# A change to a kernel

A Trainium2 kernel in raw Bass. Each change is traced through the code before it is run; then its result is given, and at the end why.

## The inputs

From the reference program:

~~~python
kernel_name = 'mk_early_fusion_d2_tok_img768_r4_3fa488'
~~~

The reference program's inputs, by name, type and shape:

~~~text
x: float32 [16, 1, 224, 224]
txt: float32 [16, 128, 192]
L0_tok_W: float32 [192, 256]
L0_attn_W_A: float32 [192, 12]
L0_attn_W_V: float32 [192, 192]
L0_attn_W_proj: float32 [192, 192]
L0_attn_b_proj: float32 [192]
L0_ffn_in_weight: float32 [768, 192]
L0_ffn_in_bias: float32 [768]
L0_ffn_out_weight: float32 [768, 192]
L1_attn_sc_token: float32 [1, 196, 192]
L1_attn_W_qkv: float32 [192, 576]
L1_attn_W_proj: float32 [192, 192]
L1_attn_b_proj: float32 [192]
L1_ffn_w_router: float32 [4, 192]
L1_ffn_gamma1: float32 [192]
L1_ffn_beta1: float32 [192]
L1_ffn_w1: float32 [1344, 192]
L1_ffn_b1: float32 [1344]
L1_ffn_w2: float32 [384, 960]
L1_ffn_b2: float32 [384]
~~~

## The kernel

This version passes the check below. Parts that the changes do not touch are left out, as marked.

~~~python
import numpy as np
import concourse.bass as bass
from concourse import mybir
from contextlib import ExitStack
B = 16
IMG, TXT, SC = 196, 128, 196
N = IMG + TXT
C = 192
P, T = 108, 3
KC = 96
KP = 128
H, D = 12, 16
# ... lines 13 to 24 left out
SCALE = float(D) ** -0.5
Q_PARTS = (0, 0, 0, 1, 1, 2)
K_PARTS = (0, 1, 2, 0, 1, 0)
GROUPS = 3
# ... lines 29 to 31 left out
ORDER_1 = (
# ... lines 33 to 35 left out
    "t2_1 m s p s a m m m s hid0 norm den hid1 spread0 m hid2 hid3 hid4 hid5 m m s proj4_0.0 m proj4_0.1 m proj4_1 s m out_0.0 s ln4_0 ln4_1 s out_0.1 out_0.2 out_0.3 spread1 r a ln4_2 p hab out_1.0 ln4_3 pack2 out_1.1",
# ... lines 37 to 48 left out
OFF_1 = {"den": -1, "recip": -1, "spread": -1, "norm": -1, "proj4": -1, "ln4": -1, "hx": -1, "t4": -1, "t5": -1,
# ... lines 50 to 53 left out
ORDER_2 = (
    "a m m m v_0.0 s m den m s m pack2 v_0.1 m m s scale0 v_1.0 m scale1",
# ... lines 56 to 64 left out
OFF_2 = {"den": -1, "recip": -1, "spread": -1, "norm": -1, "fin": -1, "end": -1, "v": 0, "out": 0, "pack2": 0,
# ... lines 66 to 68 left out
def has(i, lo, hi):
    return not isinstance(i, int) or lo <= i <= hi
# ... lines 71 to 78 left out
    def __init__(self, sem, per, primed=1, first=0):
        self.sem, self.per, self.primed, self.first, self.passed = sem, per, primed, first, 0
    def at(self, i, n):
        return (i + self.primed) * self.per + n
class Ring:
    def __init__(self, name, banks, uses, signal, first):
        self.banks, self.nb, self.side, self.shared = banks, banks.shape[1], 0, ()
        self.start = {use: u for u, (use, _) in enumerate(uses)}
# ... lines 87 to 93 left out
    def skip(self, eng, who, i, use):
        u = self.start[use]
        if who == "pe":
            for v in range(u - self.nb, u):
                self.emptied_at(eng, i if v >= 0 else i - 1, v % len(self.uses))
            eng.wait_ge(self.full.sem, self.full.at(i, u))
            eng.sem_inc(self.full.sem, 1)
        elif self.uses[u] == who:
            s = self.free[who]
            eng.wait_ge(s.sem, s.at(i, self.uses[:u].count(who)))
            eng.sem_inc(s.sem, 1)
    def emptied_at(self, eng, i, u):
        s = self.free[self.uses[u]]
        eng.wait_ge(s.sem, s.at(i, self.uses[:u + 1].count(self.uses[u])))
    def filled(self, eng, i, use):
        eng.wait_ge(self.full.sem, self.full.at(i, self.start[use] + 1))
    def emptied(self, eng, i, use):
        self.emptied_at(eng, i, self.start[use])
    def bank(self, eng, i, use):
        u = self.start[use]
        if self.sharing(i):
            self.emptied_at(eng, i if u else i - 1, u - 1 if u else len(self.uses) - 1)
            return self.banks[:, self.side, :]
        if u >= self.nb:
            self.emptied_at(eng, i, u - self.nb)
        else:
# ... lines 120 to 122 left out
            self.emptied_at(eng, i - 1, p)
        return self.banks[:, u % self.nb, :]
    def at(self, i, use):
        return self.banks[:, self.side if self.sharing(i) else self.start[use] % self.nb, :]
    def sharing(self, i):
        return isinstance(i, int) and i in self.shared
    def all_emptied(self, eng, i, n):
        for e, s in self.free.items():
            eng.wait_ge(s.sem, s.at(i, self.uses[:n].count(e)))
class Attention:
    def __init__(self, name, kt, rows, halves, values, order, offsets, lin, mps, signal, first):
# ... lines 134 to 137 left out
        self.units = GROUPS * self.per
# ... lines 139 to 142 left out
        for slot, words in enumerate(order):
            q = (slot // kt + 1) % GROUPS
            if slot % kt == 0:
                m = 0
            for word in words.split():
                step, _, part = word.partition(".")
                offset = offsets.get(step, offsets.get(base(step)))
                if self.begin is None and offset is not None and has(first + offset, 0, B - 1):
# ... lines 151 to 154 left out
                elif word == "a":
                    self.items.append(("a", (sums - 1) % (GROUPS * kt), 0))
# ... lines 157 to 175 left out
        self.mps = Ring(name + "_mps", mps, mps_uses, signal, first)
        self.end = max(n for n, x in enumerate(self.items) if self.live(x, B)) + 1
        self.lin_end = sum(kind == "step" and what in self.lin.start and not part for kind, what, part in self.items[:self.end])
        self.lin.passed(lin_passed)
        self.mps.passed(mps_passed)
# ... lines 181 to 183 left out
        self.copied = signal(name + "_copied", GROUPS)
# ... lines 185 to 188 left out
        self.normed = signal(name + "_normed", 1)
        self.maxed = signal(name + "_maxed", GROUPS)
        self.rows_in = signal(name + "_rows_in", 16 * GROUPS)
# ... lines 192 to 195 left out
        self.pack_in = [signal(f"{name}_pack_in{q}", 64) for q in range(GROUPS)]
    def live(self, item, i):
# ... lines 198 to 202 left out
        return has({"s": i, "a": i - (what == GROUPS * self.kt - 1)}.get(kind, i + (what == 0 or kind == "m" and what[0] == 0)), 0, B - 1)
    def prob(self, n):
# ... lines 205 to 207 left out
        v = n - q * (self.single is not None) - NP
# ... lines 209 to 211 left out
def build(nc, A):
# ... lines 213 to 215 left out
    with ctx:
        def sb(name, shape, dt=fp32):
            return ctx.enter_context(nc.sbuf_tensor(name, shape, dt))
        primed = []
        def signal(name, per=1, prime=1, first=0):
            s = Signal(ctx.enter_context(nc.semaphore(name)), per, prime - first, first)
            if per and prime:
                primed.append(s)
            return s
        w_tok = sb("w_tok", [128, 2, C])
        w_a = sb("w_a", [KP, 2, H])
# ... lines 227 to 232 left out
        w_p1 = sb("w_p1", [128, GROUPS, C])
# ... lines 234 to 237 left out
        w_2 = sb("w_2", [128, FT, C])
        w_2a = sb("w_2a", [128, GROUPS, C])
        b_2 = sb("b_2", [P, 2, C])
        ident = sb("ident", [128, 128])
        identb = sb("identb", [128, 128], bf16)
        dft = sb("dft", [KP, T, 2, 2, FW])
        idft = sb("idft", [KP, 2, 2, N // 2])
        cum = sb("cum", [B * E, B * E])
        cum8 = sb("cum8", [B * E, B * 8])
        dsm = sb("dsm", [P, 36])
        drec = sb("drec", [P, 36])
        bc = sb("bc", [128, GROUPS, N])
        pT = sb("pT", [128, 2, IMG])
        hin = sb("hin", [P, T, C])
        h = sb("h", [P, T, C])
        xn1 = sb("xn1", [P, T, C])
        xn2 = sb("xn2", [P, T, C])
        xn3 = sb("xn3", [P, T, C])
        st = sb("st", [P, T, 6])
        mean = [sb(f"mean{n}", [P, T, 2]) for n in range(4)]
        root = [sb(f"root{n}", [P, 2, T]) for n in range(4)]
        vars4 = sb("vars4", [P, 4, 2, T])
        minus_half = sb("minus_half", [P, 2, T])
        xT1 = sb("xT1", [KP, 2, N])
        xT2 = sb("xT2", [KP, 2, N])
        xS = sb("xS", [KP, 2, NK1])
        nmz = sb("nmz", [H, 1])
        zsum = sb("zsum", [H, 1])
        zrec = sb("zrec", [H, 1])
        zexp = sb("zexp", [H, N])
        vz = sb("vz", [KP, T, C + H])
        vf = sb("vf", [FW, 2, 2, C + H])
        ta = sb("ta", [FW, 2, C])
        of = sb("of", [KP, 2, 2, C])
# ... lines 272 to 276 left out
        qpack = sb("qpack", [KP, H, N], bf16)
        kpack = sb("kpack", [KP, H, NK1P], bf16)
        v1 = sb("v1", [KP, KT1 - 1, H, 32])
        v1s = sb("v1s", [128, GROUPS, 4, 32])
        v2 = sb("v2", [KP, KT2, H, 32])
# ... lines 282 to 287 left out
        prob = sb("prob", [128, NP + GROUPS, N])
        av = sb("av", [128, GROUPS, N])
# ... lines 290 to 314 left out
        hxb = sb("hxb", [P, T, C])
        fin = sb("fin", [P, T, C])
        lin = ctx.enter_context(nc.psum_tensor("lin", [128, 2, 512], fp32))
        mps = ctx.enter_context(nc.psum_tensor("mps", [128, 3, 512], fp32))
        sps = ctx.enter_context(nc.psum_tensor("sps", [128, 2, 512], fp32))
# ... lines 320 to 324 left out
        hx_d = dram("hx_d", (B, P, T, C))
        y_d = dram("y_d", (B, KP, 2, N))
        pr_d = dram("pr_d", (B * E, N))
        cnt_d = dram("cnt_d", (B, E, N))
        gm_d = dram("gm_d", (P, T, B * 8))
        rec_d = dram("rec_d", (4, GROUPS * N))
        one = Attention("own_shared", KT1, TK1, 2, v1, ORDER_1, OFF_1, lin, mps, signal, -2)
        two = Attention("own", KT2, TK2, 1, v2, ORDER_2, OFF_2, lin, mps, signal, -1)
        front, moe = one.lin, two.lin
# ... lines 334 to 342 stand in the diff
                if has(i, 0, B - 1):
                    quad(att, i, what)
            elif kind == "a":
                j = i - 1 if what == GROUPS * att.kt - 1 else i
                if has(j, 0, B - 1):
                    sums(att, j, i, what)
            elif kind == "m":
                if has(att.batch(i, what[0]), 0, B - 1):
                    maxima(att, i, *what)
                else:
                    att.mps.skip(eng, who, i, ("m",) + what)
            elif kind == "r":
                if has(att.batch(i, what), 0, B - 1):
                    rows(att, i, what)
                else:
                    att.mps.skip(eng, who, i, ("r", what))
            elif kind == "p":
                if isinstance(i, int) and i in PICKED[att is two]:
                    step("p", 0, 0, "p", None, i)
            elif what == "shared":
                if isinstance(i, int) and i == -1:
                    step(what, 0, 0, what, None, i)
            else:
# ... lines 366 to 368 left out
                elif what in att.lin.start and not part:
                    att.lin.skip(eng, who, i, what)
        def iteration(eng, who, i, att, quad, sums, maxima, rows, step):
            for n, entry in enumerate(att.items):
                first, last = (isinstance(i, int) and i == k for k in (att.first_pass, B))
                if not (first and n < att.begin or last and n >= att.end):
                    item(eng, who, i, att, quad, sums, maxima, rows, step, entry)
        def woven(i):
            def held(entry):
# ... lines 378 to 380 left out
                return kind == "a" and what == two.kt - 1 and not any(x[1] == "proj4_1" for x in passed)
            passed, order = [], []
            rest = [(n, x) for n, x in enumerate(two.items) if i == B or n >= two.begin]
            for n, x in enumerate(one.items):
# ... lines 385 to 388 left out
                while rest and (0.025 + 1.144 * rest[0][0] / len(two.items)) * len(one.items) <= n and not held(rest[0][1]):
                    order.append((two, rest.pop(0)[1]))
            return order + [(two, x) for _, x in rest]
        def turn(eng, run_one, run_two, start=None):
            for i in (B - 1, B):
                if start:
                    start()
                for att, entry in woven(i):
                    if att is one:
# ... lines 398 to 400 left out
        def first_loop(eng, run, after):
# ... lines 402 to 404 left out
            with eng.Fori(1, PICKED[0][0]) as i:
# ... lines 406 to 410 left out
        def second_loop(eng, run, after):
# ... lines 412 to 414 left out
            with eng.Fori(PICKED[1][-1] + 1, B - 2) as i:
                run(i)
            for i in range(B - 2, B + 1):
                run(i)
        def nothing(*_):
            pass
        def comes_first(att, j):
            return att is two and isinstance(j, int) and j == 0
        loads_tok, loads_first, loads, setup_dve, setup_pe, setup_act, setup_pool, sc_first, sc_rest, sc_mid, sc_pieces, sc_scr, sc_pack = (
# ... lines 424 to 429 stand in the diff
        ln2_done = signal("ln2_done")
        ln3_done = signal("ln3_done")
        ln4_done = signal("ln4_done", 2)
        spread_known = [signal(f"ln{n + 1}_spread") for n in range(4)]
        root_known = [signal(f"ln{n + 1}_root") for n in range(4)]
        vars_known = [signal(f"ln{n + 1}_vars", 2 if n == 3 else 1) for n in range(4)]
        nmz_ready = signal("nmz_ready")
        zs_ready = signal("zs_ready")
# ... lines 438 to 459 left out
        TOKENS = [(w_tok, A["w_tok"]), (ident, A["ident"])]
        FIRST = [(w_a, A["w_a"]), (w_v0, A["w_v0"]), (dft, A["dft"]),
                 (idft, A["idft"]), (w_p0, A["w_p0"])]
        LOADS = [
            (w_in, A["w_in"]), (b_in, A["b_in"]), (w_qkv, A["w_qkv"]), (w_out, A["w_out"]),
            (w_r, A["w_r"]), (gamma, A["gamma"]), (beta, A["beta"]), (w_p1, A["w_p1"]), (w_1, A["w_1"]),
            (cum, A["cum"]), (cum8, A["cum8"])]
# ... lines 467 to 473 left out
        def _(sp):
# ... lines 475 to 480 left out
            sp.dma_start(xS[0:KC, :, N:NK1], A["sc"]).then_inc(loads.sem, 16)
            for dst, src in LOADS[4:]:
                sp.dma_start(dst.ap(), src).then_inc(loads.sem, 16)
            sp.dma_start(w_2[:, :, :], A["w_2"][:, 0]).then_inc(loads.sem, 16)
            sp.dma_start(w_2s, A["w_2"][:, 1]).then_inc(loads.sem, 16)
            sp.dma_start(w_2a[:, :, :], A["w_2a"][0]).then_inc(loads.sem, 16)
            sp.dma_start(w_2as, A["w_2a"][1]).then_inc(loads.sem, 16)
            sp.dma_start(b_2[:, :, :], A["b_2"].partition_broadcast(P)).then_inc(loads.sem, 16)
            def shared_keys():
# ... lines 490 to 495 left out
                for r, s in enumerate(K_PARTS):
                    sp.dma_start(kpack[r * D:(r + 1) * D, :, N:NK1],
                                 scr_k[s, :, 0:SC].rearrange("(d h) n -> d h n", d=D)).then_inc(sc_pack.sem, 16)
                sp.wait_ge(sc_pack.sem, 16 * 6)
            def to_dram(att, j):
# ... lines 501 to 503 left out
                def queries(m, p1, r, n):
                    sp.dma_start(scr_q[r:r + n, 128 * m:128 * m + p1, :].rearrange("s p n -> p s n"),
                                 piece[0:p1, m, Q_PARTS[r]:Q_PARTS[r] + 1, :].broadcast_to([p1, n, N])).then_inc(att.scr_in.sem, 16)
# ... lines 507 to 519 left out
            def pack(att, j, q):
                sp.wait_ge(att.scr_in.sem, att.scr_in.at(j, 128))
                sp.sem_inc(gate_sp.sem)
                sp.wait_ge(att.exped.sem, att.exped.at(j - 1, att.per * (q + 1)))
                if comes_first(att, j):
                    sp.wait_ge(one.exped.sem, one.exped.at(B - 1, one.per * (q + 1)))
                sp.dma_start(qpack[0:6 * D, 4 * q:4 * q + 4, 0:N],
                             scr_q.rearrange("s (d h) n -> (s d) h n", d=D)[:, 4 * q:4 * q + 4, :]).then_inc(att.pack_in[q].sem, 16)
                for r, n in ((0, 3), (3, 2), (5, 1)):
                    sp.dma_start(kpack[r * D:(r + n) * D, 4 * q:4 * q + 4, 0:N],
# ... lines 530 to 535 stand in the diff
                    if comes_first(att, j):
                        sp.wait_ge(one.inverted.sem, one.inverted.at(B - 1, 1))
                    sp.dma_start(dsm[:, :], av[D:128:32, :, :]).then_inc(att.den_in.sem, 16)
                elif k == 0:
                    sp.wait_ge(att.inverted.sem, att.inverted.at(j, 1))
                    sp.wait_ge(att.bc_in.sem, att.bc_in.at(j - 1, 64))
                    if comes_first(att, j):
                        sp.wait_ge(one.bc_in.sem, one.bc_in.at(B - 1, 64))
                    sp.dma_start(rec_d.rearrange("h (c e) -> (h c) e", e=36), drec[:, :]).then_inc(att.rec_out.sem, 16)
                else:
                    sp.wait_ge(att.rec_out.sem, att.rec_out.at(j, 16))
                    sp.wait_ge(att.normed.sem, att.normed.at(j - 1, 1))
                    if comes_first(att, j):
                        sp.wait_ge(one.normed.sem, one.normed.at(B - 1, 1))
                    for hd in range(4):
                        n = 32 if hd == 0 and att is one else D
                        sp.dma_start(bc[32 * hd:32 * hd + n, :, :], rec_d[hd].partition_broadcast(n)).then_inc(att.bc_in.sem, 16)
            def first_step(name, k, c, what, j, i):
# ... lines 554 to 557 left out
                elif name in ("den", "spread"):
# ... lines 559 to 596 left out
            def second_step(name, k, c, what, j, i):
# ... lines 598 to 601 left out
                elif name == "todram":
                    to_dram(two, j)
                elif name in ("den", "spread"):
                    denominators(two, name, k, j)
                elif name == "pack":
                    pack(two, j, k)
                elif name == "end":
                    sp.wait_ge(fin_ready.sem, fin_ready.at(j, 1))
                    sp.dma_start(A["out"][j].rearrange("(t p) c -> p t c", p=P), fin[:, :, :]).then_inc(stored.sem, 16)
# ... lines 611 to 615 left out
            first_loop(sp, lambda i: iteration(sp, "sp", i, one, *none, first_step),
                       {PICKED[0][0] - 1: lambda: fetch_picks(0), PICKED[0][-1]: begin_second})
            turn(sp, lambda i, x: item(sp, "sp", i, one, *none, first_step, x), lambda i, x: item(sp, "sp", i, two, *none, second_step, x))
            fetch_picks(1)
            second_loop(sp, lambda i: iteration(sp, "sp", i, two, *none, second_step), {PICKED[1][-1]: lambda: store_picks(1)})
            sp.wait_ge(stored.sem, stored.at(B - 1, 16))
        @block.gpsimd
        def _(pool):
            def load_x(j):
# ... lines 625 to 631 stand in the diff
                    *((v1s[32 * hd:32 * hd + LAST1, :, hd, D:D + 1], 1.0) for hd in range(4)), (kpack[0:KC, :, NK1:NK1P], 0.0),
                    (kpack[6 * D:6 * D + 3, :, 0:NK1], 1.0), (yA[KC:KC + 1, :, :], 1.0), (bc[:, :, :], 1.0))
            def memsets(sets, done):
                for n, (x, value) in enumerate(sets):
                    if n + done:
                        pool.wait_ge(setup_pool.sem, n + done)
                    nc.gpsimd.memset(x, value).then_inc(setup_pool.sem, 1)
                pool.wait_ge(setup_pool.sem, done + len(sets))
            memsets(FEW, 0)
            assert len(FEW) + len(REST) == MEMSETS_POOL
            def shared_pieces():
                for m, p in enumerate(SCK):
# ... lines 644 to 666 left out
            def reciprocal_roots(n, j):
# ... lines 668 to 670 left out
                if n == 3:
                    nc.gpsimd.tensor_scalar(vars4[:, n, 1], mean[n][:, :, 1], 1.0 + EPS5, EPS4 * EPS5, ALU.mult,
# ... lines 673 to 677 left out
            def first_step(name, k, c, what, j, i):
# ... lines 679 to 681 left out
                elif name in ("ln1", "ln2", "ln3", "ln4"):
                    if k == 1:
                        reciprocal_roots(number(name) - 1, j)
                        if name == "ln1" and isinstance(i, int) and i == -2:
# ... lines 686 to 688 left out
                elif name == "xload":
# ... lines 690 to 693 left out
                    load_x(j)
# ... lines 695 to 700 left out
            def second_step(name, k, c, what, j, i):
                if name == "qk":
                    parts(two, moe, j, i, k)
                elif name == "hold":
                    moe.emptied(pool, i - 1, "out_1")
                    if comes_first(two, j):
                        pool.wait_ge(hab_ready.sem, hab_ready.at(B - 1, 16))
                    pool.wait_ge(fin_ready.sem, fin_ready.at(j - 1, 1))
                    pool.sem_inc(gate_pool.sem)
                    nc.gpsimd.tensor_copy(acc2[:, :, :], acc[:, :, :]).then_inc(held.sem, 1)
            none = (nothing,) * 4
# ... lines 712 to 720 stand in the diff
                for m, p in enumerate(SCK):
                    act.wait_ge(setup_pe.sem, m + 1)
                    nc.scalar.copy(piece[0:p, m, 0, 0:SC], mps[0:p, m, 0:SC]).then_inc(sc_first.sem, 1)
                act.wait_ge(setup_pool.sem, MEMSETS_POOL)
                act.wait_ge(setup_pe.sem, 3)
                nc.scalar.copy(v1[:, KT1 - 2, :, 0:D], sps[:, 0, 0:C].rearrange("p (h d) -> p h d", d=D)).then_inc(setup_act.sem, 1)
                act.wait_ge(setup_pe.sem, 4)
                for hd in range(4):
                    p = slice(32 * hd, 32 * hd + LAST1)
                    done = nc.scalar.copy(v1s[p, :, hd, 0:D], sps[p, 1, 0:C].rearrange("p (q h d) -> p q h d", h=4, d=D)[:, :, hd, :])
# ... lines 731 to 738 left out
            def first_parts(att, ring, j, i, what, m):
                ring.filled(act, i, what)
                if att is one and isinstance(j, int) and j == 0:
# ... lines 742 to 746 left out
            def values(att, ring, j, i, what, k):
# ... lines 748 to 751 left out
                for s in range(2 - k):
                    done = nc.scalar.copy(att.values[0:att.rows, 2 * k + s, :, 0:D],
                                          tiles2(ring.at(i, what))[0:att.rows, s, :].rearrange("p (h d) -> p h d", d=D))
                done.then_inc(ring.free["act"].sem, 1)
            def by_two(ring, i, what, k, dst):
                tiles = slice(0, 2) if k == 0 else slice(2, 3)
                ring.filled(act, i, what)
                nc.scalar.copy(dst[0:P, tiles, 0:C], tiles2(ring.at(i, what))[0:P, 0:2 - k]).then_inc(ring.free["act"].sem, 1)
            def first_step(name, k, c, what, j, i):
                if name == "shared":
                    shared_keys()
                    return
                if c != one.parts[what] - 1:
# ... lines 765 to 771 stand in the diff
                elif name == "t1":
                    transposed(front, i, what, xT1, k)
                elif name == "t2":
                    transposed(front, i, what, xT2, k)
                elif name == "t3":
                    transposed(front, i, what, xS, k)
                elif name == "t4":
                    transposed(front, i, what, xTa, k)
                elif name == "inv":
# ... lines 781 to 783 left out
                elif name == "zv":
                    act.wait_ge(nmz_ready.sem, nmz_ready.at(j, 1))
                    nc.scalar.activation(zexp[:, :], front.at(i, "zv")[0:H, 0:N], ACT.Exp, bias=nmz[:, 0:1],
# ... lines 787 to 789 left out
                elif name == "dft":
                    front.filled(act, i, what)
                    nc.scalar.copy(vf[:, k, :, :], front.at(i, what)[0:FW].rearrange("p (f c) -> p f c", f=2)[:, :, 0:C + H]
# ... lines 793 to 807 left out
            def second_step(name, k, c, what, j, i):
                if c != two.parts[what] - 1:
                    return
                if name == "hid":
                    moe.filled(act, i, "out_1")
                    if comes_first(two, j):
                        front.filled(act, B - 2, "out_1")
                    hidden(moe, i, what, k, False)
                elif name == "qk":
                    first_parts(two, moe, j, i, what, k)
                elif name == "v":
                    values(two, moe, j, i, what, k)
            def quad(att, i, n):
                if att is one and isinstance(i, int) and i == 0 and n == 0:
# ... lines 822 to 828 left out
                nc.scalar.activation(prob[0:rows, slot, :], sps[0:rows, n % 2, 0:N], ACT.Exp,
                                     scale=SCALE).then_inc(att.exped.sem, 1)
            def sums(att, j, i, slot):
                if slot % att.kt == att.kt - 1:
                    q = slot // att.kt
                    act.wait_ge(att.summed.sem, att.summed.at(j, att.per * (q + 1)))
                    if q == 0 and att is one:
                        att.lin.emptied(act, i, "proj4_1")
                    elif q == 0:
                        act.wait_ge(att.normed.sem, att.normed.at(i - 1, 1))
                        if comes_first(att, j):
                            front.emptied(act, B, "proj4_1")
                    nc.scalar.copy(av[:, q, :], aps[:, 0:N]).then_inc(att.copied.sem, 1)
            def rows(att, i, q):
                att.mps.filled(act, i, ("r", q))
                act.wait_ge(att.rows_in.sem, att.rows_in.at(att.batch(i, q), 16 * q))
                if q == 0 and comes_first(att, att.batch(i, q)):
                    act.wait_ge(one.rows_in.sem, one.rows_in.at(B - 1, 16 * GROUPS))
                nc.scalar.copy(mT[:, :], att.mps.at(i, ("r", q))[0:12, 0:N // 2].bitcast(bf16)).then_inc(att.mps.free["act"].sem, 1)
                att.mps.emptied(act, i, ("r", q))
                act.dma_start(qpack[6 * D:6 * D + 3, 4 * q:4 * q + 4, :], mT[:, :]).then_inc(att.rows_in.sem, 16)
            first_loop(act, lambda i: iteration(act, "act", i, one, quad, sums, nothing, rows, first_step),
                       {-2: lambda: act.wait_ge(loads.sem, 16 * NLOAD)})
            turn(act, lambda i, x: item(act, "act", i, one, quad, sums, nothing, rows, first_step, x),
                 lambda i, x: item(act, "act", i, two, quad, sums, nothing, rows, second_step, x))
            second_loop(act, lambda i: iteration(act, "act", i, two, quad, sums, nothing, rows, second_step), {})
        @block.vector
        def _(dve):
            for x in (xT1[KC:KP, :, :], vz[KC:KP, :, :], xT2[KC:KP, :, :], qpack[KC:KP, :, :], cntb[:, :, :],
# ... lines 858 to 860 left out
            def shared_keys():
                dve.wait_ge(loads_tok.sem, 16 * len(TOKENS))
                nc.vector.tensor_copy(identb[:, :], ident[:, :]).then_inc(setup_dve.sem, 1)
                for m, p in enumerate(SCK):
                    dve.wait_ge(sc_first.sem, m + 1)
                    nc.vector.tensor_tensor(rest[0:p, m, 0:SC], mps[0:p, m, 0:SC], piece[0:p, m, 0, 0:SC],
# ... lines 867 to 883 left out
            def normalised(src, dst, n, scales):
                for t in range(T):
                    done = nc.vector.tensor_scalar(dst[:, t, :], src[:, t, :], mean[n][:, t, 0:1], scales[:, t:t + 1],
                                                   ALU.subtract, ALU.mult)
# ... lines 888 to 901 left out
            def rests(att, ring, j, i, what, m):
                ring.filled(dve, i, what)
                dve.wait_ge(att.first.sem, att.first.at(j, m + 1))
                if att is one and isinstance(j, int) and j == 0:
                    dve.wait_ge(sc_pieces.sem, 2)
                if comes_first(att, j):
                    dve.wait_ge(one.third.sem, one.third.at(B - 1, 3))
                dve.wait_ge(att.third.sem, att.third.at(j - 1, m + 1))
# ... lines 910 to 921 stand in the diff
                done.then_inc(att.normed.sem, 1)
            turns = [0, 0]
            def pick(k):
                half = slice(HALF * k, HALF * (k + 1))
                at, turns[k] = turns[k], turns[k] + 1
                if at == 0:
                    dve.wait_ge(picks_in.sem, 16 * (k + 1))
                    nc.vector.memset(work[half, N:], 2.0)
# ... lines 930 to 937 left out
            def first_step(name, k, c, what, j, i):
                free = front.free["dve"].sem
                if name == "shared":
                    shared_keys()
                    return
                if c != one.parts[what] - 1:
                    return
                if name == "p":
                    pick(0)
# ... lines 947 to 953 stand in the diff
                        front.emptied(dve, i, "proj_1")
                    layernorm(k, j, 1, h, xn2, ln2_done)
                elif name == "ln3":
                    if k == 0:
                        front.emptied(dve, i, "out_1")
                    layernorm(k, j, 2, h, xn3, ln3_done)
                elif name == "zv":
                    front.filled(dve, i, "zv")
                    nc.vector.tensor_reduce(nmz[:, 0:1], front.at(i, "zv")[0:H, 0:N], AX.X, ALU.max,
                                            negate=True).then_inc(nmz_ready.sem, 1)
                elif name == "zs":
                    front.emptied(dve, i, "zv")
                    link(nc.vector.reciprocal(zrec[:, :], zsum[:, :]))
                    nc.vector.tensor_scalar(zexp[:, :], zexp[:, :], zrec[:, 0:1], 1.0 / N, ALU.mult,
                                            ALU.mult).then_inc(zs_ready.sem, 1)
                elif name == "zt":
                    front.filled(dve, i, "zt")
                    nc.vector.tensor_copy(vz[0:P, :, C:C + H], front.at(i, "zt")[0:P, 0:T * H]
                                          .rearrange("p (t h) -> p t h", t=T)).then_inc(free, 1)
                elif name == "of":
                    front.emptied(dve, i, "dft_1")
                    def times(dst, part, other):
                        return nc.vector.tensor_tensor(
                            dst.rearrange("p f (h d) -> p f h d", d=D),
                            vf[:, part, :, 0:C].rearrange("p f (h d) -> p f h d", d=D),
                            vf[:, other, :, C:C + H].rearrange("p f (h a) -> p f h a", a=1).broadcast_to([FW, 2, H, D]),
                            ALU.mult)
# ... lines 981 to 992 left out
                elif name == "proj":
                    if k == 0:
                        dve.wait_ge(hc_ready.sem, hc_ready.at(j - 1, 16))
                    residual(front, i, what, k, h, hin)
# ... lines 997 to 1002 left out
                elif name == "norm":
                    normalise(one, j, [(av[:, :, :], 0, 3)])
# ... lines 1005 to 1030 left out
                elif name == "prob":
                    dve.wait_ge(pe_ready.sem, pe_ready.at(j, 1))
                    link(nc.vector.tensor_reduce(lmx[:, :], pr[:, :, :], AX.X, ALU.add))
                    link(nc.vector.reciprocal(nta[:, :], lmx[:, :]))
                    for t in range(T):
                        done = nc.vector.tensor_scalar(pr[:, t, :], pr[:, t, :], nta[:, t:t + 1], None, ALU.mult)
# ... lines 1037 to 1041 left out
            def counts_out(k):
# ... lines 1043 to 1047 left out
                nc.vector.tensor_tensor(gateall[half, :], selall[half, :], pall[half, :], ALU.mult).then_inc(picked.sem, 1)
# ... lines 1049 to 1053 left out
            def maxima(att, i, q, n):
                use = ("m", q, n)
                att.mps.filled(dve, i, use)
                bank = att.mps.at(i, use)[0:P]
# ... lines 1058 to 1062 left out
                nc.vector.tensor_reduce(dst, src, AX.X, ALU.max, negate=True).then_inc(att.mps.free["dve"].sem, 1)
                if n != att.mu - 1:
                    return
                att.mps.emptied(dve, i, use)
# ... lines 1067 to 1076 left out
            def second_step(name, k, c, what, j, i):
                if c != two.parts[what] - 1:
# ... lines 1079 to 1081 left out
                elif name == "scale":
                    dve.wait_ge(moe_in.sem, moe_in.at(j, 96))
                    moe.filled(dve, i, "v_1")
                    nc.vector.tensor_tensor(yT[:, k, :], yB[:, k, :], cntb[:, k, :], ALU.mult).then_inc(yT_ready.sem, 1)
                elif name == "qk":
                    rests(two, moe, j, i, what, k)
# ... lines 1088 to 1094 left out
                elif name == "norm":
                    moe.filled(dve, i - 1, "fin_1")
                    normalise(two, j, [(xT1[:, :, :], 0, 2), (xT2[:, 0:1, :], 2, 3)])
                elif name == "recip":
                    invert(two, j)
# ... lines 1100 to 1102 left out
                elif name == "end":
# ... lines 1104 to 1106 left out
                    link(nc.vector.tensor_tensor(
                        fin[:, :, :].rearrange("p t (k c) -> p (t k) c", k=8), acc2[:, :, :].rearrange("p t (k c) -> p (t k) c", k=8),
                        gm8[:, :, :].rearrange("p t (k a) -> p (t k) a", a=1).broadcast_to([P, T * 8, C // 8]), ALU.mult))
# ... lines 1110 to 1113 left out
            def run_two(i):
                restart()
                iteration(dve, "dve", i, two, nothing, nothing, maxima, nothing, second_step)
            first_loop(dve, run_one, {PICKED[0][-1]: lambda: counts_out(0)})
            turn(dve, lambda i, x: item(dve, "dve", i, one, nothing, nothing, maxima, nothing, first_step, x),
                 lambda i, x: item(dve, "dve", i, two, nothing, nothing, maxima, nothing, second_step, x), restart)
            second_loop(dve, run_two, {PICKED[1][-1]: lambda: counts_out(1)})
        @block.tensor
        def _(pe):
            mm = nc.tensor.matmul
# ... lines 1124 to 1129 left out
            def shared_keys():
                for m, p in enumerate(SCK):
                    for k in range(2):
                        done = mm(mps[0:p, m, 0:SC], w_qkv[:, k, C + m * 128:C + m * 128 + p], xS[:, k, N:NK1],
                                  start=k == 0, stop=k == 1)
                    done.then_inc(setup_pe.sem, 1)
                for k in range(2):
                    done = mm(sps[0:TK1, 0, 0:C], xS[:, k, (KT1 - 2) * TK1:(KT1 - 1) * TK1], w_qkv[:, k, 2 * C:],
                              start=k == 0, stop=k == 1)
                done.then_inc(setup_pe.sem, 1)
                for hd in range(4):
                    for k in range(2):
                        done = mm(sps[32 * hd:32 * hd + LAST1, 1, 0:C], xS[:, k, (KT1 - 1) * TK1:NK1], w_qkv[:, k, 2 * C:],
# ... lines 1143 to 1149 left out
            def transposes(ring, i, what, k, src):
                b = ring.bank(pe, i, what)
                for t in range(T):
                    done = nc.tensor.transpose(b[0:KC, t * P:(t + 1) * P],
                                               src[:, t, k * KC:(k + 1) * KC], ident[0:P, 0:P])
                done.then_inc(ring.full.sem, 1)
            def by_token(ring, i, what, t, acts, weights, rows, last):
                b = ring.bank(pe, i, what) if t % 2 == 0 else ring.at(i, what)
                for k, (x, w) in enumerate(zip(acts, weights)):
                    done = mm(tiles2(b)[0:rows, t % 2, :], x[:, t * rows:(t + 1) * rows], w,
# ... lines 1160 to 1162 left out
            def by_token_half(ring, i, what, t, half, acts, weights, last):
                b = ring.bank(pe, i, what) if t % 2 == 0 and half == 0 else ring.at(i, what)
                for k in range(3 * half, 3 * half + 3):
                    done = mm(tiles2(b)[0:P, t % 2, :], acts[k][:, t * P:(t + 1) * P], weights[k],
# ... lines 1167 to 1169 left out
            def by_channel(ring, i, what, m, x, w, c0, size):
                b = ring.bank(pe, i, what)
                c = c0 + m * size
                for k in range(2):
                    done = mm(b[0:size, 0:N], w[:, k, c:c + size], x[:, k, 0:N], start=k == 0, stop=k == 1)
                done.then_inc(ring.full.sem, 1)
            def quad(att, i, n):
# ... lines 1177 to 1180 left out
                if n == 0 and att is one and isinstance(i, int) and i == 0:
# ... lines 1182 to 1187 left out
                if r == att.single:
                    for hd in range(4):
                        done = mm(sps[32 * hd:32 * hd + 32, n % 2, 0:N], kpack[:, 4 * q + hd, k * att.rows:NK1P],
# ... lines 1191 to 1193 left out
                mm(sps[0:rows, n % 2, 0:N], kpack[:, 4 * q + hd, k * att.rows:k * att.rows + rows],
                   qpack[:, 4 * q + hd, :], start=True, stop=True).then_inc(att.scored.sem, 1)
            def sums(att, j, i, slot):
# ... lines 1197 to 1200 left out
                if k == 0:
                    pe.wait_ge(att.copied.sem, att.copied.at(j, q))
                    if q == 0 and comes_first(att, j):
                        pe.wait_ge(one.copied.sem, one.copied.at(B - 1, GROUPS))
                n0 = att.per * q + 4 * k
                if 4 * k == att.single:
                    pe.wait_ge(att.exped.sem, att.exped.at(j, n0 + 1))
                    mm(aps[:, 0:N], v1s[:, q].rearrange("p h d -> p (h d)"), prob[:, att.prob(n0)[0], :],
                       start=False, stop=True).then_inc(att.summed.sem, 1)
                    return
                for hd in range(4):
                    n = n0 + hd
                    pe.wait_ge(att.exped.sem, att.exped.at(j, n + 1))
                    mm(aps[32 * hd:32 * hd + 32, 0:N], att.values[:, k, 4 * q + hd, :], prob[:, att.prob(n)[0], :],
                       start=k == 0, stop=k == kt - 1 and att.single is None).then_inc(att.summed.sem, 1)
            def maxima(att, i, q, n):
                use = ("m", q, n)
                if n == 0:
                    if att is one and isinstance(i, int) and i == -1:
                        shared_in()
                    if q == 0 and comes_first(att, att.batch(i, q)):
                        last = one.mps.start[("r", 2)]
                        for v in range(last - 2, last + 1):
                            one.mps.emptied_at(pe, B - 1, v)
                    pe.wait_ge(att.pack_in[q].sem, att.pack_in[q].at(att.batch(i, q), 64))
                bank = att.mps.bank(pe, i, use)
# ... lines 1227 to 1230 left out
                for s, (hd, t) in enumerate(divmod(u, T) for u in units):
                    done = mm(bank[0:P, s * SC:s * SC + k1 - k0], qpack[0:6 * D, 4 * q + hd, t * P:(t + 1) * P],
                              kpack[0:6 * D, 4 * q + hd, k0:k1], start=True, stop=True)
                done.then_inc(att.mps.full.sem, 1)
            def rows(att, i, q):
                bank = att.mps.bank(pe, i, ("r", q))
# ... lines 1237 to 1240 left out
                                               mp[:, t].rearrange("p s h -> p (s h)"), identb[0:P, 0:P])
                done.then_inc(att.mps.full.sem, 1)
            def pair(x, w, c0=0):
                return [x[:, k, :] for k in range(2)], [w[:, k, c0:] for k in range(2)]
            def first_step(name, k, c, what, j, i):
                if name == "shared":
                    shared_keys()
                    return
# ... lines 1249 to 1255 stand in the diff
                        done = mm(tiles2(b)[0:n, c, :], pT[:, f, c * P:c * P + n], w_tok[:, f, :],
                                  start=f == 0, stop=f == 1)
                    if last:
                        done.then_inc(front.full.sem, 1)
                elif name == "t1":
                    pe.wait_ge(ln1_done.sem, ln1_done.at(j, 1))
                    transposes(front, i, what, k, xn1)
                elif name == "zv":
                    if isinstance(i, int) and i == -2:
# ... lines 1265 to 1267 left out
                    for f in range(2):
                        done = mm(b[0:H, 0:N], w_a[:, f, :], xT1[:, f, :], start=f == 0, stop=f == 1)
                    done.then_inc(front.full.sem, 1)
                elif name == "val":
                    front.emptied(pe, i, "t1_1")
                    by_token(front, i, what, 2 * k + c, *pair(xT1, w_v0), P, last)
                elif name == "zt":
# ... lines 1275 to 1277 left out
                    for t in range(T):
                        done = nc.tensor.transpose(b[0:P, t * H:(t + 1) * H], zexp[:, t * P:(t + 1) * P], ident[0:H, 0:H])
                    done.then_inc(front.full.sem, 1)
                elif name == "dft":
# ... lines 1282 to 1284 left out
                    for t in range(T):
                        done = mm(b[0:FW, 256 * c:256 * c + C + H], dft[:, t, k, c, :], vz[:, t, :],
# ... lines 1287 to 1289 left out
                elif name == "inv":
                    pe.wait_ge(of_ready.sem, of_ready.at(j, 1))
                    b = front.bank(pe, i, what) if c == 0 else front.at(i, what)
                    for n in range(2):
                        done = mm(b[0:KC, 256 * c:256 * c + N // 2], of[:, n, c, k * KC:(k + 1) * KC], idft[:, n, c, :],
# ... lines 1295 to 1303 left out
                elif name == "hid":
                    front.emptied(pe, i, "t2_1")
                    by_channel(front, i, what, k, xT2, w_in, 0, 128)
# ... lines 1307 to 1319 left out
                elif name == "proj4":
                    pe.wait_ge(one.normed.sem, one.normed.at(j, 1))
                    by_token(front, i, what, 2 * k + c, nav1,
                             [w_p1[:, q, :] for q in range(GROUPS)], P, last)
# ... lines 1324 to 1326 left out
                elif name == "log":
                    front.emptied(pe, i, "t4_1")
                    b = front.bank(pe, i, what)
                    for t in range(T):
                        for f in range(2):
                            done = mm(b[0:P, t * E:(t + 1) * E], xTa[:, f, t * P:(t + 1) * P], w_r[:, f, :],
                                      start=f == 0, stop=f == 1)
                    done.then_inc(front.full.sem, 1)
                elif name == "prt":
                    b = front.bank(pe, i, what)
                    pe.wait_ge(pr_ready.sem, pr_ready.at(j, 1))
                    for t in range(T):
                        done = nc.tensor.transpose(b[0:E, t * P:(t + 1) * P], pr[:, t, :], ident[0:P, 0:P])
                    done.then_inc(front.full.sem, 1)
                elif name == "t5":
# ... lines 1342 to 1347 stand in the diff
                    by_channel(moe, i, what, k, yT, w_1, FH, 128)
                elif name == "hid":
                    pe.wait_ge(yT_ready.sem, yT_ready.at(j, 2))
                    by_channel(moe, i, what, k, yT, w_1, 0, 128)
                elif name == "v":
                    pe.wait_ge(yT_ready.sem, yT_ready.at(j, 2))
                    by_token(moe, i, what, 2 * k + c, *pair(yT, w_1, FH + 2 * C), P, last)
                elif name == "out":
                    moe.emptied(pe, i - 1, f"hid{FT - 1}")
                    by_token_half(moe, i, what, 2 * k + c // 2, c % 2, [g[:, f, :] for f in range(FT)],
                                  [w_2[:, f, :] for f in range(FT)], last)
                elif name == "fin":
                    pe.wait_ge(two.normed.sem, two.normed.at(j, 1))
                    by_token(moe, i, what, 2 * k + c, nav2,
                             [w_2a[:, q, :] for q in range(GROUPS)], P, last)
            def pick_products(k):
                (moe if k else front).all_emptied(pe, PICKED[k][-1], None)
                pe.wait_ge(picked.sem, 4 * k + 1)
                mm(lin[0:B * E, 0, 0:N], cum[:, :], selall[:, :], start=True, stop=True).then_inc(pick_sums.sem, 1)
                pe.wait_ge(picked.sem, 4 * k + 2)
                for t in range(T):
                    done = mm(lin[0:P, 1, t * B * 8:(t + 1) * B * 8], gateall[:, t * P:(t + 1) * P], cum8[:, :], start=True, stop=True)
# ... lines 1370 to 1374 left out
            turn(pe, lambda i, x: item(pe, "pe", i, one, quad, sums, maxima, rows, first_step, x),
                 lambda i, x: item(pe, "pe", i, two, quad, sums, maxima, rows, second_step, x))
            front.all_emptied(pe, B, one.lin_end)
            moe.all_emptied(pe, 0, None)
            second_loop(pe, lambda i: iteration(pe, "pe", i, two, quad, sums, maxima, rows, second_step),
                        {PICKED[1][-1]: lambda: pick_products(1)})
def kernel(**inputs):
# ... lines 1382 to 1392 left out
    def by_heads(w):
        w = _np.pad(w.reshape(GROUPS, 4, D, C), ((0, 0), (0, 0), (0, 32 - D), (0, 0)))
        return w.reshape(GROUPS, 128, C).transpose(1, 0, 2)
# ... lines 1396 to 1412 left out
    heads = _np.arange(C).reshape(H, D).T.reshape(-1)
    heads = _np.concatenate([heads, C + heads, 2 * C + _np.arange(C)])
    mlp = _np.concatenate([_np.arange(FH), FH + heads])
    arrays = {
        "x": a["x"].reshape(B, nh, 16, nh, 16).transpose(0, 2, 4, 1, 3).reshape(B, 2, 128, IMG).transpose(0, 2, 1, 3),
        "txt": a["txt"],
# ... lines 1419 to 1427 left out
        "w_p1": with_bias(by_heads(a["L1_attn_W_proj"]), a["L1_attn_b_proj"], D, 0),
# ... lines 1429 to 1435 left out
        "ident": _np.eye(128, dtype=_np.float32),
# ... lines 1437 to 1451 left out
~~~

## The check

Each version is built for the chip and then run in the instruction-level simulator with its race detector on. The run must end, and the outputs must be finite and agree with the reference within bounds. A version can fail by a data race, a semaphore race, a deadlock, NaN or inf, wrong values, a read of memory that it has not written, or a refusal by the build. The simulator fills memory that was never written with NaN and refuses most reads of bytes that still belong to an earlier tile.

## Change 1, to the kernel above

~~~diff
--- before.py
+++ after.py
@@ -334,9 +334,18 @@
         front.side, front.shared = 0, (B - 1, B)
         moe.side, moe.shared = 1, (-1, 0)
         PICKED = (range(B // 2 + 1, B - 1), range(1, 6))
+        spread = [g[0:P, :, :].rearrange("p f n -> p (f n)")[:, 384 * q:384 * q + 384] for q in range(GROUPS)]
+        last_banks = (mps[:, 1, 0:N], mps[:, 2, 0:N], sps[:, 0, 0:N])
         nav1 = [av[:, q, :] for q in range(GROUPS)]
         nav2 = [xT1[:, 0, :], xT1[:, 1, :], xT2[:, 0, :]]
         acc2 = hc
+        def x_loaded(eng, j):
+            if isinstance(j, int) and j == 0:
+                eng.wait_ge(x_first.sem, 48)
+            else:
+                eng.wait_ge(x_in.sem, x_in.at(j - 1, 48))
+        def ends(att, j):
+            return att is two and isinstance(j, int) and j == B - 1
         def item(eng, who, i, att, quad, sums, maxima, rows, step, entry):
             kind, what, part = entry
             if kind == "s":
@@ -424,6 +433,11 @@
             signal(n, 0) for n in ("loads_tok", "loads_first", "loads", "setup_dve", "setup_pe", "setup_act", "setup_pool", "sc_first",
                                    "sc_rest", "sc_mid", "sc_pieces", "sc_scr", "sc_pack"))
         x_in = signal("x_in", 48, prime=0)
+        spread_ready = signal("spread_ready", 3, prime=0)
+        last_sums = signal("last_sums", 1, prime=0)
+        last_inverted = signal("last_inverted", 1, prime=0)
+        last_spread = signal("last_spread", 3, prime=0)
+        x_first = signal("x_first", 48, prime=0)
         hab_ready = signal("hab_ready", 16)
         hc_ready = signal("hc_ready", 16)
         ln1_done = signal("ln1_done")
@@ -530,6 +544,8 @@
                                  scr_k[0:n].rearrange("s (d h) n -> (s d) h n", d=D)[:, 4 * q:4 * q + 4, :]
                                  ).then_inc(att.pack_in[q].sem, 16)
             def denominators(att, name, k, j):
+                if ends(att, j):
+                    return
                 if name == "den":
                     sp.wait_ge(att.copied.sem, att.copied.at(j, GROUPS))
                     sp.wait_ge(att.inverted.sem, att.inverted.at(j - 1, 1))
@@ -625,7 +641,6 @@
                 pool.dma_start(pT[:, :, :], A["x"][j]).then_inc(x_in.sem, 16)
                 pool.dma_start(hin[IMG - P:P, 1, :], A["txt"][j, 0:2 * P - IMG, :]).then_inc(x_in.sem, 16)
                 pool.dma_start(hin[:, 2, :], A["txt"][j, 2 * P - IMG:TXT, :]).then_inc(x_in.sem, 16)
-            load_x(0)
             FEW = ((of[64:KP, :, :, :], 0.0), (aT[KC:KP, :, :], 0.0), (aT[KC:KC + 1, :, :], 1.0), (minus_half[:, :, :], -0.5))
             REST = ((xS[KC:KP, :, :], 0.0), (v1[:, :, :, :], 0.0), (kpack[KC:KP, :, :], 0.0), (yA[KC:KP, :, :], 0.0),
                     (v1[:, :, :, D:D + 1], 1.0), (v1s[:, :, :, :], 0.0), (v2[:, :, :, :], 0.0), (v2[0:P, :, :, D:D + 1], 1.0),
@@ -712,9 +727,12 @@
             first_loop(pool, lambda i: iteration(pool, "pool", i, one, *none, first_step), {})
             turn(pool, lambda i, x: item(pool, "pool", i, one, *none, first_step, x), lambda i, x: item(pool, "pool", i, two, *none, second_step, x))
             second_loop(pool, lambda i: iteration(pool, "pool", i, two, *none, second_step), {})
-            pool.wait_ge(x_in.sem, x_in.at(B - 1, 48))
+            pool.wait_ge(x_in.sem, x_in.at(B - 2, 48))
         @block.scalar
         def _(act):
+            act.dma_start(pT[:, :, :], A["x"][0]).then_inc(x_first.sem, 16)
+            act.dma_start(hin[IMG - P:P, 1, :], A["txt"][0, 0:2 * P - IMG, :]).then_inc(x_first.sem, 16)
+            act.dma_start(hin[:, 2, :], A["txt"][0, 2 * P - IMG:TXT, :]).then_inc(x_first.sem, 16)
             for s in primed:
                 act.sem_inc(s.sem, s.at(s.first, 0) + s.passed)
             def shared_keys():
@@ -765,7 +783,7 @@
                     return
                 if name == "tok":
                     front.filled(act, i, "tok")
-                    act.wait_ge(x_in.sem, x_in.at(j, 48))
+                    x_loaded(act, j)
                     b = tiles2(front.at(i, "tok"))
                     nc.scalar.copy(hin[:, 0, :], b[0:P, 0, :])
                     nc.scalar.copy(hin[0:IMG - P, 1, :], b[0:IMG - P, 1, :]).then_inc(front.free["act"].sem, 1)
@@ -910,12 +928,26 @@
                 nc.vector.tensor_tensor(rest[:, m, :], ring.at(i, what)[:, 0:N], piece[:, m, 0, :],
                                         ALU.subtract).then_inc(ring.free["dve"].sem, 1)
             def invert(att, j):
+                if ends(att, j):
+                    return
                 dve.wait_ge(att.den_in.sem, att.den_in.at(j, 16))
                 dve.wait_ge(att.rec_out.sem, att.rec_out.at(j - 1, 16))
                 if comes_first(att, j):
                     dve.wait_ge(one.rec_out.sem, one.rec_out.at(B - 1, 16))
                 nc.vector.reciprocal(drec[:, :], dsm[:, :]).then_inc(att.inverted.sem, 1)
             def normalise(att, j, nav):
+                if ends(att, j):
+                    dve.wait_ge(last_sums.sem, 1)
+                    nc.vector.reciprocal(drec[:, :], mps[0:P, 0, 0:T * H]).then_inc(last_inverted.sem, 1)
+                    dve.wait_ge(last_inverted.sem, 1)
+                    for q in range(GROUPS):
+                        nc.vector.tensor_copy(spread[q].rearrange("p (h d) -> p h d", d=32), drec[:, 12 * q:12 * q + 12].unsqueeze(2).broadcast_to([P, 12, 32])
+                                              ).then_inc(spread_ready.sem, 1)
+                    for q, x in enumerate((xT1[:, 0, :], xT1[:, 1, :], xT2[:, 0, :])):
+                        dve.wait_ge(last_spread.sem, q + 1)
+                        done = nc.vector.tensor_tensor(x, av[:, q, :], last_banks[q], ALU.mult)
+                    done.then_inc(att.normed.sem, 1)
+                    return
                 dve.wait_ge(att.bc_in.sem, att.bc_in.at(j, 64))
                 for x, q0, q1 in nav:
                     done = nc.vector.tensor_tensor(x, av[:, q0:q1, :], bc[:, q0:q1, :], ALU.mult)
@@ -947,7 +979,7 @@
                 elif name == "ln1":
                     if k == 0:
                         front.emptied(dve, i, "tok")
-                        dve.wait_ge(x_in.sem, x_in.at(j, 48))
+                        x_loaded(dve, j)
                     layernorm(k, j, 0, hin, xn1, ln1_done)
                 elif name == "ln2":
                     if k == 0:
@@ -1249,7 +1281,7 @@
                 last = c == one.parts[what] - 1
                 if name == "tok":
                     if c == 0:
-                        pe.wait_ge(x_in.sem, x_in.at(j, 48))
+                        x_loaded(pe, j)
                     b = front.bank(pe, i, what) if c == 0 else front.at(i, what)
                     n = P if c == 0 else IMG - P
                     for f in range(2):
@@ -1342,6 +1374,18 @@
                     pe.wait_ge(ln4_done.sem, ln4_done.at(j, 2))
                     transposes(front, i, what, k, xn5)
             def second_step(name, k, c, what, j, i):
+                if name == "den" and ends(two, j):
+                    for q in range(GROUPS):
+                        pe.wait_ge(two.copied.sem, two.copied.at(j, q + 1))
+                        for t in range(T):
+                            done = mm(mps[0:P, 0, 12 * q + 4 * t:12 * q + 4 * t + 4], av[:, q, t * P:(t + 1) * P], ident[:, D:128:32], start=True, stop=True)
+                    done.then_inc(last_sums.sem, 1)
+                    for q in range(GROUPS):
+                        pe.wait_ge(spread_ready.sem, q + 1)
+                        for t in range(T):
+                            done = mm(last_banks[q][:, t * P:(t + 1) * P], spread[q][:, 128 * t:128 * t + 128], ident[0:P, 0:P], start=True, stop=True)
+                        done.then_inc(last_spread.sem, 1)
+                    return
                 last = c == two.parts[what] - 1
                 if name == "qk":
                     pe.wait_ge(yT_ready.sem, yT_ready.at(j, 2))
~~~

### Trace

**Step 1. The hunks.**
- H1: names `spread` (three 384-column views of `g[0:P]`), `last_banks` (mps banks 1 and 2, sps bank 0), `x_loaded`, `ends`.
- H2: five unprimed semaphores: spread_ready, last_sums, last_inverted, last_spread, x_first.
- H3: SP `denominators` returns for layer two, j = 15.
- H4, H5, H6: `load_x(0)` leaves Pool; Pool's last wait becomes `x_in.at(B - 2, 48)`; Activation loads batch 0 into pT and hin on x_first.
- H7, H9, H10: the tok and ln1 waits use `x_loaded`.
- H8: DVE `invert` returns and `normalise` takes an on-chip path at j = 15.
- H11: PE `den` for j = 15 writes mps bank 0, then the three last_banks.

**Step 2. Counts of x_in.** With prime=0 and first=0, `primed` is 0, so `at(j - 1, 48)` = 48j. Load 1 raises the semaphore to 48, load 2 to 96, load 15 to 720. Batch 1 waits for 48, batch 8 for 384, batch 15 for 720. The final Pool wait is (14)·48+48 = 720. Batch 0 is reached only with an integer j, since the printed Fori begins at i = 1. It waits for x_first at 48, the sum of three DMAs, which is the full count the Trainium skill's DMA page asks for. All four consumers (PE tok, ACT tok, DVE ln1, final Pool wait) moved together.

**Step 3. Batch 0 bytes.** The DMAs fill pT, hin rows 88..107 of tile 1, and tile 2. ACT's own copies fill tile 0 and rows 0..87 of tile 1, so they are disjoint. No cast is visible, and HWDGE accepts a plain copy. Does Pool's load 1 overtake them? Its waits stand in lines 690 to 693, left out. Any wait on the consumption of batch 0 includes x_first through the consumers. A hidden wait on x_in there would matter, but none is printed.

**Step 4. When the new path runs.** `den`, `recip`, `spread`, `norm` have offset -1, so j = 15 falls at i = 16, an integer, in the last trips of `second_loop`. At i = 15, j is 14 and takes the old path. In ORDER_2 the first words are `a m m m v_0.0 s m den`. The first `a` has index (0-1) mod 9 = 8, which belongs to batch 15 at i = 16. ACT therefore copies av group 2 before anything depends on PE's den, and PE has issued its last sums. `copied.at(15, q+1)` = 48+q+1 reaches 51. No cycle there.

**Step 5. Can PE and DVE block each other?** PE in den waits for spread_ready. DVE reaches norm after m skips, which wait only on its own free semaphore, and after `moe.filled(dve, i - 1, "fin_1")`, a fill of trip 15. `recip` returns. PE's fourth m skip at i = 16 needs DVE's skips of the first three, placed ahead of norm. DVE then waits for last_sums, incremented before PE's spread_ready waits; next come last_inverted, three copies, and last_spread 1, 2, 3. Each wait has an earlier producer.

**Step 6. PSUM bank reuse.** Bank 0 of mps: do maxima or row readers of trip 15 still run? At i = 16 the m items are dead, so PE calls `skip`; for u = 0 the range is -3..-1, which waits for the last three uses of trip 15, and skips or banks before that waited for earlier ones, the ACT `r` reads included. All three mps banks are thus drained before den. For sps bank 0, the last reader is ACT's exp; PE's own sums waited `exped` up to the last quad of batch 15. The s items at i = 16 are dead. No engine shares a bank: DVE reads bank 0 before PE is released to write bank 1, and reads bank 1 while PE may write bank 2, a different bank.

**Step 7. Overwriting g.** `spread` covers columns 0..1151 of 6·324 = 1944, going by FT = 6 from `by_token_half`; g's declaration is left out. Its last reader is PE `out` for batch 15 at i = 15 (offset 0). DVE writes after last_sums, raised by a later PE matmul, and matmuls complete in program order per the Trainium skill's TensorE page. Hidden units of batch 16 do not exist. Closed.

**Step 8. drec, xT1, xT2.** The old wait on `rec_out.at(j - 1, 16)` is gone. DMA of drec for batch 14 could still be reading? norm(14) on DVE waited `bc_in.at(14, 64)`, and SP issued those bc DMAs only after `rec_out.at(j, 16)`. Ordered. drec write to its read as copy source waits last_inverted, which covers the same-engine hazard. xT1/xT2 reuse is held by the fin_1 wait, still ahead of the call. The single increment of normed sits on the last of three in-order DVE operations.

**Step 9. Arithmetic and shapes.** `ident[:, D:128:32]` picks columns 16, 48, 80, 112. With lhsT [128,108] the output is [108,4]: the denominator of head hd for token tP+p, at column 12q+4t+hd; total 36 = T·H. Each is a one-shot start=True group, so the cleared bits lose nothing. The copy puts drec[12q+4t+hd] at spread column 128t+32hd+d. The second product, lhsT [108,128] by ident [108,108], yields [128,108] with row 32hd+d, column tP+p, exactly av's layout. Each bank takes 324 fp32, under 512.

**Step 10. Rows outside the heads.** Formerly bc rows 16..31 for layer two held old or unit values; now row 16 becomes 1 and the others 0 times a reciprocal. This matters only if w_2a has nonzero rows there. `by_heads` pads them with zeros; w_2a's own line is left out, but layer two adds b_2 separately and row 16 under the old path held denominator times a stale factor, which could only have been correct with a zero weight. Denominators are positive exp sums, so there is no inf. The identity product over 128 av rows needs all finite; the fin products already used every row, and the banks were fully written by 32-wide value blocks.

**Step 11. Legality.** DVE reads one PSUM input beside SBUF, writes fp32 SBUF; PE writes only PSUM, operands fp32 at partition 0. `unsqueeze(2).broadcast_to` is a form that the other printed code builds with a rearrange; whether the access pattern object offers it is not shown. The semaphore total grows by five and cannot be formed.

**Step 12. Removed SP work.** With den and spread gone for j = 15, nothing printed waits on den_in, bc_in, inverted or rec_out of layer two at 15: such waits use j-1 or the returned branches. SP still waits for `fin_ready` and `stored`.

**Step 13. Weighing.** No fault was found. The riskiest access is the write of mps and sps banks at i = 16, closed by the ring `skip` waits and by `pe.wait_ge(att.exped.sem, att.exped.at(j, n + 1))`. Residual doubt lies in the left-out xload waits, `unsqueeze` and the semaphore total. The forecast is a pass.

Verdict before the run: it passes the check (chance of passing: 84 in 100).

### Result

The version passed the check.

## Why change 1 passed

A near version was refused by the build:

~~~text
AssertionError: ran out of SBUF while allocating tensor hxb (dt.float32[108, 3, 192]); need 2304B, have 1792B (base=227552, top=229344)
  line 1493, in kernel: build(nc, aps)
  line 316, in build: hxb = sb("hxb", [P, T, C])
  line 218, in sb: return ctx.enter_context(nc.sbuf_tensor(name, shape, dt))
~~~

From that version to this one:

~~~diff
--- before.py
+++ after.py
@@ -247,5 +247,4 @@
         dsm = sb("dsm", [P, 36])
         drec = sb("drec", [P, 36])
-        spread = sb("spread", [P, GROUPS, 12, 32])
         bc = sb("bc", [128, GROUPS, N])
         pT = sb("pT", [128, 2, IMG])
@@ -336,4 +335,5 @@
         moe.side, moe.shared = 1, (-1, 0)
         PICKED = (range(B // 2 + 1, B - 1), range(1, 6))
+        spread = [g[0:P, :, :].rearrange("p f n -> p (f n)")[:, 384 * q:384 * q + 384] for q in range(GROUPS)]
         last_banks = (mps[:, 1, 0:N], mps[:, 2, 0:N], sps[:, 0, 0:N])
         nav1 = [av[:, q, :] for q in range(GROUPS)]
@@ -942,5 +942,5 @@
                     dve.wait_ge(last_inverted.sem, 1)
                     for q in range(GROUPS):
-                        nc.vector.tensor_copy(spread[0:P, q], drec[:, 12 * q:12 * q + 12].unsqueeze(2).broadcast_to([P, 12, 32])
+                        nc.vector.tensor_copy(spread[q].rearrange("p (h d) -> p h d", d=32), drec[:, 12 * q:12 * q + 12].unsqueeze(2).broadcast_to([P, 12, 32])
                                               ).then_inc(spread_ready.sem, 1)
                     for q, x in enumerate((xT1[:, 0, :], xT1[:, 1, :], xT2[:, 0, :])):
@@ -1384,5 +1384,5 @@
                         pe.wait_ge(spread_ready.sem, q + 1)
                         for t in range(T):
-                            done = mm(last_banks[q][:, t * P:(t + 1) * P], spread[0:P, q, 4 * t:4 * t + 4].rearrange("p h d -> p (h d)"), ident[0:P, 0:P], start=True, stop=True)
+                            done = mm(last_banks[q][:, t * P:(t + 1) * P], spread[q][:, 128 * t:128 * t + 128], ident[0:P, 0:P], start=True, stop=True)
                         done.then_inc(last_spread.sem, 1)
                     return
~~~

The easiest place to break was storage for the spread reciprocals. The near version allocated `spread = sb("spread", [P, GROUPS, 12, 32])`: 1152 fp32, or 4608 B per partition. The build stopped at `hxb`, needing 2304 B with 1792 B left (229344 - 227552), 512 B short. The rule is the message's: allocations must end below the top. Without that tensor 6400 B are free at that point; `hxb` and `fin` take 4608 B, leaving 1792 B.

This version takes columns 0 to 1151 of `g[0:P, :, :]` instead, so reuse must be safe. The code makes it so. `out` has offset 0, so PE's last reads of `g` are at i = 15. The new `den` branch runs at i = 16. DVE writes `spread[q]` only after `dve.wait_ge(last_sums.sem, 1)`, which a later matmul raises, and the Trainium skill's TensorE page says matmuls complete in program order. PE reads each third after `pe.wait_ge(spread_ready.sem, q + 1)`.

The borrowed banks hold too: the ring's `skip` drains the three mps banks, and the last sums wait on `exped` before sps bank 0 is reused. The simulator run accepts these orders; the chip was not run.

The trace in hindsight. The forecast was right. Step 7 decided the reuse of `g`, with steps 5 and 6 for the handshake and banks. Step 1 is false in its numbering: "H11: PE `den`" is the tenth hunk, since the diff prints ten; "H4, H5, H6" cover two hunks, the fourth and fifth. The other recounts hold: 720 for `x_in`, 51 for `copied`, 36 sums, 324 columns. The trace made no SBUF count, the point where the near version failed, though this diff adds no SBUF tensor. Steps 3, 7 and 10 rested partly on left-out lines (the `xload` waits, the declaration of `g`, the zeros of `w_2a`). The pass settles `unsqueeze` and the semaphore total from step 11, and for this run those left-out lines.

To carry over. When a late one-time step needs scratch in a nearly full SBUF, count the bytes of a new tensor against what later allocations need; if a dead buffer is reused instead, find its last reader and the wait that puts the new write after it.
